# A change to a kernel

A Trainium2 kernel in raw Bass. Each change is traced through the code before it is run; then its result is given, and at the end why.

## The inputs

From the reference program:

~~~python
kernel_name = 'mk_xattn_ffn_d2_seqx_r4_a6fc45'
~~~

The reference program's inputs, by name, type and shape:

~~~text
x: float32 [16, 112, 256]
ctx_1024: float32 [16, 375, 256]
mask_BxSxS2_bk1: bool [16, 112, 375]
L0_xattn_Wq: float32 [16, 256, 16]
L0_xattn_bq: float32 [16, 16]
L0_xattn_Wk: float32 [16, 256, 16]
L0_xattn_bk: float32 [16, 16]
L0_xattn_Wv: float32 [16, 256, 16]
L0_xattn_bv: float32 [16, 16]
L0_xattn_Wo: float32 [256, 256]
L0_xattn_bo: float32 [256]
L0_ffn_w1: float32 [8, 256, 128]
L0_ffn_b1: float32 [8, 128]
L0_ffn_w2: float32 [8, 128, 256]
L0_ffn_b2: float32 [8, 256]
L0_ffn_centroids: float32 [8, 256]
L0_ffn_w_route: float32 [8, 256]
L1_xattn_Wq: float32 [256, 256]
L1_xattn_Wk: float32 [256, 256]
L1_xattn_Wv: float32 [256, 256]
L1_xattn_gru_wih: float32 [768, 256]
L1_xattn_gru_whh: float32 [768, 256]
L1_xattn_gru_bih: float32 [768]
L1_xattn_gru_bhh: float32 [768]
L1_xattn_slot_norm_w: float32 [256]
L1_xattn_input_norm_w: float32 [256]
L1_ffn_scale: float32 [256]
L1_ffn_centroids: float32 [8, 256]
L1_ffn_up_w: float32 [8, 256, 1024]
L1_ffn_down_w: float32 [8, 512, 256]
~~~

## The kernel

This version passes the check below. Parts that the changes do not touch are left out, as marked.

~~~python
import struct
from contextlib import ExitStack
import concourse.bass as bass
from concourse import mybir
F32 = mybir.dt.float32
F32R = mybir.dt.float32r
BF16 = mybir.dt.bfloat16
U8 = mybir.dt.uint8
U32 = mybir.dt.uint32
I32 = mybir.dt.int32
ALU = mybir.AluOpType
ACT = mybir.ActivationFunctionType
AX = mybir.AxisListType
def top_parts(value, count):
    parts = []
    for _ in range(count):
        part, = struct.unpack("<f", struct.pack("<I", struct.unpack("<I", struct.pack("<f", value))[0] & 0xFFFF0000))
# ... lines 18 to 20 left out
B, S, D, KEYS = 16, 112, 256, 375
P = 128
DC = D // P
H, DK = 16, 16
HC = P // DK
KT = 3
KP = KEYS // KT
HP = 32
E0, F0 = 8, 128
# ... lines 30 to 34 left out
NORM_EPS = 1e-12
# ... lines 36 to 45 left out
def norm_roots(pool, sig, wait, apart, mv, half, tmp, mean, roots, at):
    var = mv[:, :, 1]
    pool.sem_inc(apart.sem, 1)
    pool.tensor_scalar(tmp[:, 0, :], var, LN_EPS, None, ALU.add).then_inc(sig.sem, 1)
    pool.wait_ge(*wait(1))
    pool.sem_inc(apart.sem, 1)
    pool.tensor_tensor(roots[:, 0, at], tmp[:, 0, :], half, ALU.pow).then_inc(sig.sem, 1)
# ... lines 53 to 60 left out
    pool.tensor_scalar(tmp[:, 3, :], tmp[:, 2, :], RMS_EPS, None, ALU.add).then_inc(sig.sem, 1)
    pool.wait_ge(*wait(5))
    pool.sem_inc(apart.sem, 1)
    pool.tensor_tensor(roots[:, 1, at], tmp[:, 3, :], half, ALU.pow).then_inc(sig.sem, 1)
    pool.sem_inc(apart.sem, 1)
    pool.tensor_copy(mean[:, at], mv[:, :, 0]).then_inc(sig.sem, 1)
def phase_1(nc, ctx, a, t):
    def sb(name, shape, dt=F32):
        return ctx.enter_context(nc.sbuf_tensor(name, shape, dt))
    def psum(name, shape):
        return ctx.enter_context(nc.psum_tensor(name, shape, F32))
    def sem(name):
        return ctx.enter_context(nc.semaphore(name))
    x_all, ident, xnT_all, gates_all = t["x_all"], t["ident"], t["xnT_all"], t["gates"]
# ... lines 75 to 81 stand in the diff
    wo = sb("wo", [P, DC, D])
    bq = sb("bq", [P, DC])
    bk = sb("bk", [P, DC])
    bv = sb("bv", [P, DC])
    bo = sb("bo", [1, D])
    bvb = sb("bvb", [P, DC, P])
    bvo = sb("bvo", [P, D])
    b2 = sb("b2", [E0, D])
    cent = sb("cent", [E0, D])
    csq = sb("csq", [E0, D])
    cn = sb("cn", [E0, 3])
    cr = sb("cr", [P, DC, 2 * E0])
# ... lines 94 to 96 left out
    mhalf = sb("mhalf", [P, 1])
    rows32 = sb("rows32", [P, HP])
    shift = sb("shift", [P, 1])
    shiftq = sb("shiftq", [P, S], BF16)
# ... lines 101 to 107 stand in the diff
    maskf = [sb(f"maskf{i}", [S, KEYS]) for i in range(2)]
    ks = [[sb(f"k_{part}{i}", [P, DC, KW], F32R) for part in ("hi", "lo")] for i in range(2)]
    v = [sb(f"v{i}", [KP, KT, H * HP]) for i in range(2)]
    qT = sb("qT", [P, DC, S])
    qm = [sb(f"qm{p}", [P, DC, S]) for p in range(2)]
    qs = [[[sb(f"q_{part}{p}{i}", [P, DC, S], F32R) for part in ("hi", "lo")] for p in range(2)] for i in range(2)]
    mx = [sb(f"mx{i}", [S, H]) for i in range(2)]
    nmax = [sb(f"nmax{i}", [S, H]) for i in range(2)]
    esum = [sb(f"esum{i}", [S, H]) for i in range(2)]
    eT = sb("eT", [KP, ETQ, 4, KT * S])
    st, mv, rstd = sb("st", [S, 6]), sb("mv", [S, 2]), sb("rstd", [S, 2])
    xn, xnT = sb("xn", [S, D]), sb("xnT", [P, DC, S])
    rec, recx = sb("rec", [S, H]), sb("recx", [S, H, DK])
# ... lines 121 to 127 left out
    ex = rows[:S, 0:RING * KEYS].rearrange("p (r m) -> p r m", r=RING)
    sm = cols[:S, 0:RING * KEYS].rearrange("p (r m) -> p r m", r=RING)
    ps = psum("ps", [P, 4, 512])
    pt = psum("pt", [P, 2, 512])
    pf = psum("pf", [P, 2, 512])
    NW, NS = 5, 6
    w_in, s_in, x_in, rest_in, w2_in = (sem(n) for n in ("w_in", "s_in", "x_in", "rest_in", "w2_in"))
    loaded = [sem("loaded0"), sem("loaded1")]
    made, su_d, su_p, su_pe = sem("made"), sem("su_d"), sem("su_p"), sem("su_pe")
# ... lines 137 to 141 left out
    scored, masked, negd, exped, turned = sem("scored"), sem("masked"), sem("negd"), sem("exped"), sem("turned")
    c_act, c_dve = sem("c_act"), sem("c_dve")
    pf_pe = sem("pf_pe")
    oT_up, recd, recx_up = sem("oT_up"), sem("recd"), sem("recx_up")
    oTn_up, xa_up, stat2, root2, xn2_up = sem("oTn_up"), sem("xa_up"), sem("stat2"), sem("root2"), sem("xn2_up")
# ... lines 147 to 163 stand in the diff
        return {"f0": (xnT_up, b + 1), "f1": (q_ev, b + 1), "K0": (k_up, 2 * b + 1), "K1": (k_up, 2 * b + 2),
                "V0": (v_up, 2 * b + 1), "V1": (v_up, 2 * b + 2), "A0": (oT_up, 2 * b + 1), "A1": (oT_up, 2 * b + 2),
                "t0": (oTn_up, b + 1), "t1": (xa_up, b + 1), "t2": (xnT2_up, b + 1), "t3": (lg_up, b + 1),
                "t4": (gT_up, b + 1), "t5": (xb_up, b + 1), "u0": (su_d, 4), "u1": (su_d, 5)}[kind]
    def bank(kind, b):
        return pf[:, AT[kind, b] % 2, :]
# ... lines 170 to 176 stand in the diff
        return k % 4 // 2 * HC + 2 * j + k % 2
    def is_batch(b):
        return 0 <= b < B
    def is_quad(k):
        return 0 <= k < NQ
    block = ctx.enter_context(nc.Block())
    @block.sync
    def _(sp):
# ... lines 185 to 197 left out
        for dst, src in ((cent[:], a["cent"]),
                         (cr[:, :, E0:2 * E0], a["w_routeT"].rearrange("(c p) e -> p c e", p=P)),
                         (wo[:], a["wo"].rearrange("(c p) n -> p c n", p=P)),
                         (bv[:], a["bv"]),
                         (bo[:], a["bo"].rearrange("(o n) -> o n", o=1)),
                         (b2[:], a["b2"])):
            sp.dma_start(dst, src).then_inc(s_in, 16)
# ... lines 205 to 216 left out
    def _(pe):
# ... lines 218 to 222 left out
        def score(k):
# ... lines 224 to 228 left out
            if k:
                pe.wait_ge(masked, 4 * k)
# ... lines 231 to 233 left out
            for n, (x, y) in enumerate(passes):
                for j in range(4):
                    at = slice(j * HP, (j + 1) * HP)
                    m = pe.matmul(ps[:S, j, 0:KW], qs[par][p][x][at, c, :], ks[par][y][at, c, :],
# ... lines 238 to 240 left out
        def turn(k, j):
            i = 4 * k + j
            pe.wait_ge(exped, i + 1)
            if i >= 2:
                pe.wait_ge(*copied((i - 2) // 4, (i - 2) % 4))
            for kt in range(KT):
                m = pe.transpose(pt[:KP, j % 2, kt * S:(kt + 1) * S], ex[:, i % RING, kt * KP:(kt + 1) * KP], ident[:S, :S])
            m.then_inc(turned, 1)
        def turn_x(b):
            out = begin("f0", b)
            pe.wait_ge(xn_up, b + 1)
            for c in range(DC):
                m = pe.transpose(out[:, c * S:(c + 1) * S], xn[:, c * P:(c + 1) * P], ident[:S, :S])
            m.then_inc(pf_pe, 1)
        def queries(b):
            out = begin("f1", b)
            pe.wait_ge(xnT_up, b + 1)
            for o in range(DC):
                for c in range(DC):
                    m = pe.matmul(out[:, o * S:(o + 1) * S], wq[:, c, o * P:(o + 1) * P], xnT[:, c, :],
                                  start=(c == 0), stop=(c == DC - 1))
            m.then_inc(pf_pe, 1)
        def keys(b, o):
            out = begin(f"K{o}", b)
# ... lines 265 to 271 stand in the diff
            out = begin(f"V{n}", b)
# ... lines 273 to 279 stand in the diff
            out = begin(f"A{c}", b)
            k = 4 * b + 2 * c
            pe.wait_ge(v_up, 2 * b + 2)
            pe.wait_ge(*copied(k + 1, 2))
            pe.wait_ge(*copied(k + 1, 3))
            for p in range(2):
                for kt in range(KT):
                    for j in range(4):
                        h = head(k + p, j)
                        m = pe.matmul(out[j * HP:(j + 1) * HP, 0:S], v[b % 2][:, kt, h * HP:(h + 1) * HP],
                                      eT[:, (k + p) % ETQ, j, kt * S:(kt + 1) * S],
                                      start=(p == 0 and kt == 0), stop=(p == 1 and kt == KT - 1))
            m.then_inc(pf_pe, 1)
        def turn_sums(b):
            out = begin("t0", b)
            pe.wait_ge(recx_up, b + 1)
            for c in range(DC):
                m = pe.transpose(out[:, c * S:(c + 1) * S],
                                 recx[:, c * HC:(c + 1) * HC, :].rearrange("s h d -> s (h d)"), ident[:S, :S])
            m.then_inc(pf_pe, 1)
        def project(b):
            out = begin("t1", b)
# ... lines 302 to 305 left out
        def turn_x2(b):
            out = begin("t2", b)
            pe.wait_ge(xn2_up, b + 1)
            for c in range(DC):
                m = pe.transpose(out[:, c * S:(c + 1) * S], xn2[:, c * P:(c + 1) * P], ident[:S, :S])
            m.then_inc(pf_pe, 1)
        def logits(b):
            out = begin("t3", b)
            pe.wait_ge(xnT2_up, b + 1)
            pe.wait_ge(su_d, 5)
            for c in range(DC):
                m = pe.matmul(out[:S, 0:2 * E0], xnT_all[:, c, b * S:(b + 1) * S], cr[:, c, :],
                              start=(c == 0), stop=(c == DC - 1))
            m.then_inc(pf_pe, 1)
        def turn_gates(b):
            out = begin("t4", b)
            pe.wait_ge(gate_up, b + 1)
            pe.transpose(out[:E0, 0:S], gates_all[:, b, :], ident[:S, :S]).then_inc(pf_pe, 1)
        def gated_bias(b):
            out = begin("t5", b)
            pe.wait_ge(gT_up, b + 1)
            pe.matmul(out[:S, 0:D], gT[:, :], b2[:, :], start=True, stop=True).then_inc(pf_pe, 1)
        def bias_rows():
            out = begin("u0", 0)
            pe.wait_ge(s_in, 16 * NS)
            pe.wait_ge(su_d, 1)
            for c in range(DC):
                pe.matmul(out[:, 0:D], bvb[:, c, :], wo[:, c, :], start=(c == 0), stop=False)
            pe.matmul(out[:, 0:D], ones[0:1, :], bo[:, :], start=False, stop=True).then_inc(pf_pe, 1)
        def turn_centroids():
            out = begin("u1", 0)
            pe.wait_ge(su_d, 3)
            for c in range(DC):
                m = pe.transpose(out[:, c * E0:(c + 1) * E0], csq[:, c * P:(c + 1) * P], ident[:E0, :E0])
            m.then_inc(pf_pe, 1)
# ... lines 341 to 343 left out
        for k in PERIODS:
            b, r = k // 4, k % 4
            if is_quad(k):
                score(k)
            if is_quad(k - 1):
                turn(k - 1, 0)
# ... lines 350 to 403 stand in the diff
            if k >= ETQ:
                b_c = (k - ETQ) // 4, (k - ETQ) % 4 // 2
                act.wait_ge(*pf_done(f"A{b_c[1]}", b_c[0]))
            act.activation(eT[:, k % ETQ, j, :], pt[:KP, j % 2, 0:KT * S], ACT.Copy).then_inc(c_act, 1)
        def x_up(b):
            act.wait_ge(*pf_done("f0", b))
            act.activation(xnT[:, :, :].rearrange("p c s -> p (c s)"), bank("f0", b)[:, 0:DC * S], ACT.Copy).then_inc(xnT_up, 1)
        def keys_up(b, o):
            act.wait_ge(*pf_done(f"K{o}", b))
            if b >= 2:
                act.wait_ge(scored, 16 * (b - 1))
            act.activation(ks[b % 2][0][:, o, :], bank(f"K{o}", b)[:, 0:KW], ACT.Identity, bias=bk[:, o:o + 1]).then_inc(k_hi, 1)
        def values_up(b, n):
            act.wait_ge(*pf_done(f"V{n}", b))
            src, dst = bank(f"V{n}", b), v[b % 2]
            nt = 2 if n == 0 else 1
            to = dst[:, 2 * n:2 * n + nt, :].rearrange("k t (g q d) -> k (t g) q d", q=4, d=DK)[:, :, 0:4:3, :]
            act.activation(to, src[:KP, 0:nt * D].rearrange("k (g q d) -> k g q d", q=2, d=DK), ACT.Copy).then_inc(v_up, 1)
        def o_up(b, c):
            act.wait_ge(*pf_done(f"A{c}", b))
            if b:
                act.wait_ge(oTn_up, b)
            act.activation(oT[:, c, :], bank(f"A{c}", b)[:, 0:S], ACT.Copy).then_inc(oT_up, 1)
        def x2_up(b):
            act.wait_ge(*pf_done("t2", b))
            act.activation(xnT_all[:, :, b * S:(b + 1) * S], bank("t2", b)[:, 0:DC * S].rearrange("p (c s) -> p c s", c=DC),
                           ACT.Copy).then_inc(xnT2_up, 1)
        def gate_exp(b):
            act.wait_ge(gate_d, 4 * (b + 1))
            if b:
                act.wait_ge(gate_up, b)
            act.activation(eg[:], lgt[:], ACT.Exp, bias=ntop[:]).then_inc(gexp, 1)
        act.wait_ge(w_in, 16 * NW)
        for parts, whole in ((wks, wk), (wvs, wv)):
# ... lines 438 to 491 stand in the diff
            if b:
                dve.wait_ge(rooted, 2 * b)
            dve.bn_stats(st[:], x_all[:, b, :]).then_inc(stat, 1)
            dve.wait_ge(stat, 2 * b + 1)
            if b:
                dve.wait_ge(xn_up, b)
            dve.bn_aggr(mv[:], st[:]).then_inc(stat, 1)
        def queries_up(b):
            dve.wait_ge(*pf_done("f1", b))
            if b:
                dve.wait_ge(q_part, 2 * b)
            for c in range(DC):
                m = dve.tensor_scalar(qT[:, c, :], bank("f1", b)[:, c * S:(c + 1) * S], bq[:, c:c + 1], DK ** -0.5,
                                      ALU.add, ALU.mult)
            m.then_inc(q_ev, 1)
        def keys_lo(b, o):
            dve.wait_ge(k_hi, 2 * b + o + 1)
            dve.scalar_tensor_tensor(out=ks[b % 2][1][:, o, :], in0=bank(f"K{o}", b)[:, 0:KW], scalar=bk[:, o:o + 1],
                                     in1=ks[b % 2][0][:, o, :].bitcast(F32), op0=ALU.add, op1=ALU.subtract).then_inc(k_up, 1)
# ... lines 511 to 515 left out
        def normalise_o(b):
            dve.wait_ge(*pf_done("t0", b))
            dve.wait_ge(oT_up, 2 * b + 2)
            dve.tensor_tensor(oTn[:, :, :].rearrange("p c s -> p (c s)"), bank("t0", b)[:, 0:DC * S],
                              oT[:, :, :].rearrange("p c s -> p (c s)"), ALU.mult).then_inc(oTn_up, 1)
        def add_x(b):
            dve.wait_ge(*pf_done("t1", b))
            dve.wait_ge(biased, b + 1)
            dve.tensor_tensor(x_all[:, b, :], bank("t1", b)[:S, 0:D], x_all[:, b, :], ALU.add).then_inc(xa_up, 1)
            dve.wait_ge(xa_up, b + 1)
            dve.bn_stats(st2[:], x_all[:, b, :]).then_inc(stat2, 1)
            dve.wait_ge(stat2, 2 * b + 1)
            if b:
                dve.wait_ge(xn2_up, b)
            dve.bn_aggr(mv2[:], st2[:]).then_inc(stat2, 1)
        def choose(b):
            out = bank("t3", b)
            dve.wait_ge(*pf_done("t3", b))
            dve.tensor_copy(lg[:], out[:S, E0:2 * E0]).then_inc(gate_d, 1)
            dve.wait_ge(gate_d, 4 * b + 1)
            dve.wait_ge(root2, 6 * b + 6)
            dve.scalar_tensor_tensor(out=lgt[:], in0=out[:S, 0:E0], scalar=rs2[:, 5:6], in1=lg[:],
                                     op0=ALU.mult, op1=ALU.add).then_inc(lg_up, 1)
            dve.wait_ge(lg_up, b + 1)
            dve.max(top[:], lgt[:]).then_inc(gate_d, 1)
            dve.wait_ge(gate_d, 4 * b + 2)
            dve.tensor_scalar(ntop[:], top[:, 0:1], -1.0, None, ALU.mult).then_inc(gate_d, 1)
            dve.tensor_scalar(keep[:], lgt[:], top[:, 1:2], None, ALU.is_ge).then_inc(gate_d, 1)
        def gates(b):
            dve.wait_ge(gexp, b + 1)
            dve.tensor_tensor_reduce(ek[:], eg[:], keep[:], 1.0, 0.0, ALU.mult, ALU.add, gs[:]).then_inc(gate_c, 1)
            dve.wait_ge(gate_c, 2 * b + 1)
            dve.reciprocal(gr[:], gs[:]).then_inc(gate_c, 1)
            dve.wait_ge(gate_c, 2 * b + 2)
            dve.tensor_scalar(gates_all[:, b, :], ek[:], gr[:], None, ALU.mult).then_inc(gate_up, 1)
        def gates_up(b):
            dve.wait_ge(*pf_done("t4", b))
            dve.tensor_copy(gT[:], bank("t4", b)[:E0, 0:S]).then_inc(gT_up, 1)
        def add_bias(b):
            dve.wait_ge(*pf_done("t5", b))
            dve.tensor_tensor(x_all[:, b, :], bank("t5", b)[:S, 0:D], x_all[:, b, :], ALU.add).then_inc(xb_up, 1)
        dve.wait_ge(made, 5)
        dve.tensor_reduce(rows32[:], ident[:].rearrange("p (j r) -> p r j", j=4), AX.X, ALU.add).then_inc(made, 1)
        dve.wait_ge(made, 8)
        dve.tensor_reduce(hpar[:], hmask[:].rearrange("p (j q) -> p q j", q=2), AX.X, ALU.add).then_inc(made, 1)
        for n, part in enumerate(SHIFT):
            if n == 0:
                dve.tensor_scalar(shift[:], rows32[:, 0:1], part, None, ALU.mult).then_inc(shifted, 1)
            else:
                dve.wait_ge(shifted, n)
                dve.scalar_tensor_tensor(out=shift[:], in0=rows32[:, n:n + 1], scalar=part, in1=shift[:],
                                         op0=ALU.mult, op1=ALU.add).then_inc(shifted, 1)
        dve.wait_ge(shifted, 3)
        dve.tensor_copy(shiftq[:], shift[:, 0:1].to_broadcast([P, S])).then_inc(made, 1)
        dve.wait_ge(x_in, 16)
        stats(0)
        stats(1)
        for n, (parts, whole) in enumerate(((wks, wk), (wvs, wv))):
            dve.wait_ge(w_hi, n + 1)
# ... lines 575 to 628 stand in the diff
            pool.wait_ge(rooted, 2 * b + 1)
            pool.tensor_tensor(rstd[:, 1:2], rstd[:, 0:1], mhalf[:S, :], ALU.pow).then_inc(rooted, 1)
            pool.wait_ge(rooted, 2 * b + 2)
            if b:
                pool.wait_ge(*pf_done("f0", b - 1))
            pool.tensor_scalar(xn[:], x_all[:, b, :], mv[:, 0:1], rstd[:, 1:2], ALU.subtract, ALU.mult).then_inc(xn_up, 1)
# ... lines 635 to 643 stand in the diff
        def convert(b):
            if b >= 2:
                pool.wait_ge(masked, 16 * (b - 1))
            pool.tensor_copy(maskf[b % 2][:], mask8[b % 2][:]).then_inc(conv, 1)
        def bias(b):
            pool.wait_ge(xn_up, b + 1)
            pool.wait_ge(su_d, 4)
            pool.tensor_tensor(x_all[:, b, :], x_all[:, b, :], bvo[:S, :], ALU.add).then_inc(biased, 1)
        def queries(b):
# ... lines 653 to 665 left out
        def spread(b):
            pool.wait_ge(recd, b + 1)
            if b:
                pool.wait_ge(*pf_done("t0", b - 1))
            pool.tensor_copy(recx[:], rec[:, :].unsqueeze(2).to_broadcast([S, H, DK])).then_inc(recx_up, 1)
        def normalise2(b):
# ... lines 672 to 674 left out
            pool.tensor_scalar(rs2[:, 0:1], mv2[:, 1:2], LN_EPS, None, ALU.add).then_inc(root2, 1)
            pool.wait_ge(root2, 6 * b + 1)
            pool.tensor_tensor(rs2[:, 1:2], rs2[:, 0:1], mhalf[:S, :], ALU.pow).then_inc(root2, 1)
            pool.wait_ge(root2, 6 * b + 2)
            if b:
                pool.wait_ge(*pf_done("t2", b - 1))
# ... lines 681 to 685 left out
            pool.tensor_scalar(rs2[:, 4:5], rs2[:, 3:4], float(D), NORM_EPS ** 2, ALU.mult, ALU.max).then_inc(root2, 1)
            pool.wait_ge(root2, 6 * b + 5)
            pool.tensor_tensor(rs2[:, 5:6], rs2[:, 4:5], mhalf[:S, :], ALU.pow).then_inc(root2, 1)
# ... lines 689 to 691 left out
        pool.memset(mhalf[:], -0.5).then_inc(made, 1)
# ... lines 693 to 695 left out
        pool.wait_ge(made, 6)
        pool.affine_select(out=hmask[:], in_=hmask[:], compare_op=ALU.is_ge, fill=0.0, base=0,
                           pattern=[[-DK, HC]], channel_multiplier=1).then_inc(made, 1)
# ... lines 699 to 705 stand in the diff
        normalise(0)
        for par in range(2):
            m = pool.memset(v[par][:], 0.0)
# ... lines 709 to 723 stand in the diff
                    split(b + 1)
            elif r == 1:
# ... lines 726 to 740 stand in the diff
        return ctx.enter_context(nc.sbuf_tensor(name, shape, dt))
    def sem(name, per=1):
        return Sig(ctx.enter_context(nc.semaphore(name)), per)
    x_all, xnT_all, gates_all, w1, b1, w2 = (t[k] for k in ("x_all", "xnT_all", "gates", "w1", "b1", "w2"))
    LAG, RING = 2, 4
    passes = ((0, 0), (0, 1), (1, 0))
    w1s = [sb(f"w1_{part}", [P, DC, E0 * F0], F32R) for part in ("hi", "lo")]
    w2s = [sb(f"w2_{part}", [P, E0, D], F32R) for part in ("hi", "lo")]
    xs = [sb(f"xnT_{part}", [P, DC, B * S], F32R) for part in ("hi", "lo")]
    hid = sb("hid", [P, 2, GN])
    hs = [sb(f"hid_{part}", [P, RING, GN], F32R) for part in ("hi", "lo")]
    ph = ctx.enter_context(nc.psum_tensor("ph", [P, 2, 512], F32))
    py = ctx.enter_context(nc.psum_tensor("py", [P, 2, GB, D], F32))
# ... lines 754 to 760 left out
    st, mv, mhalf = sb("p2_st", [S, GB, 6]), sb("p2_mv", [S, GB, 2]), sb("mhalf2", [S, 1])
# ... lines 762 to 776 left out
    squared = sem("squared", GB * KT)
# ... lines 778 to 786 left out
    def _(sp):
        def load(b, par):
            sp.dma_start(rows[:, par], a["ctx"][b].rearrange("(t p) d -> p t d", p=KP)).then_inc(rows_in[par].sem, 16)
# ... lines 790 to 793 left out
        with sp.Fori(1, B // 2) as j:
            for par in range(2):
                sp.wait_ge(squared.sem, (2 * j + par - 1) * KT)
# ... lines 797 to 842 left out
    def _(act):
        def body(g, first):
            for e in range(E0):
# ... lines 846 to 848 left out
                act.activation(hid[:, e % 2, :], ph[:, e % 2, 0:GN], ACT.Gelu, bias=b1[:, e:e + 1]).then_inc(gelud.sem, 1)
# ... lines 850 to 858 left out
        def square(g, j, first):
            i, kt = j // KT, j % KT
# ... lines 861 to 866 left out
            act.activation(sqr[:], rows[:, i % 2, kt, :], ACT.Square, accum_out=rsq[:, j:j + 1]).then_inc(squared.sem, 1)
# ... lines 868 to 876 left out
    def _(dve):
        def body(g, first):
            for e in range(E0):
                dve.wait_ge(*expert(g, e + 1))
                for i in range(GB):
# ... lines 882 to 884 left out
                    dve.scalar_tensor_tensor(out=x, in0=py[:S, e % 2, i, :], scalar=gates_all[:, g * GB + i, e:e + 1],
                                             in1=x, op0=ALU.mult, op1=ALU.add).then_inc(added.sem, 1)
# ... lines 887 to 896 left out
        hi, lo = wg
# ... lines 898 to 912 left out
        dve.tensor_tensor(t["brz"][:], bih[:, 0:4], bhh[:, 0:4], ALU.add).then_inc(su.sem, 1)
# ... lines 914 to 920 left out
    def _(pool):
# ... lines 922 to 939 left out
        def row_roots(g):
            at = bass.ds(g * GB * KT, GB * KT)
            pool.wait_ge(*squared(g, GB * KT))
            pool.sem_inc(apart.sem, 1)
            pool.tensor_scalar(rms[:], rsq[:], 1.0 / D, RMS_EPS, ALU.mult, ALU.add).then_inc(rooted.sem, 1)
            pool.wait_ge(*rooted(g, 1))
            pool.sem_inc(apart.sem, 1)
            pool.tensor_tensor(t["row_root"][:, at], rms[:], half_k[:, 0:1].to_broadcast([KP, GB * KT]), ALU.pow).then_inc(rooted.sem, 1)
# ... lines 948 to 955 left out
        pool.memset(mhalf[:], -0.5).then_inc(halved.sem, 1)
# ... lines 957 to 977 left out
def context_loads(sp, a, b, cx, cT, i, c_in):
    for kt in range(KT):
        sp.dma_start(cx[:, i, kt, 0:D], a["ctx"][b, kt * KP:(kt + 1) * KP, :]).then_inc(c_in.sem, 16)
    sp.dma_start(cT[:, i], a["ctxT"][b].rearrange("(c p) m -> p c m", p=P)).then_inc(c_in.sem, 16)
def phase_3(nc, ctx, a, t):
    def sb(name, shape, dt=F32):
        return ctx.enter_context(nc.sbuf_tensor(name, shape, dt))
# ... lines 985 to 1002 left out
    mhalf = sb("mhalf3", [P, 1])
# ... lines 1004 to 1006 left out
    hs = [[sb(f"h_{part}{g}", [P, DC, GN], F32R) for part in ("hi", "lo")] for g in range(2)]
    us = [[sb(f"u_{part}{g}", [P, DC, GN], F32R) for part in ("hi", "lo")] for g in range(2)]
# ... lines 1009 to 1024 left out
    made = Sig(ctx.enter_context(nc.semaphore("x_made")))
    blanked = Sig(ctx.enter_context(nc.semaphore("x_blank")))
    apart = Sig(ctx.enter_context(nc.semaphore("x_apart")))
    c_in = [t["c_in0"], sem("c_in1", 16 * (KT + 1) * GB, "sp")]
# ... lines 1029 to 1099 left out
    def _(sp):
# ... lines 1101 to 1108 left out
        sp.dma_start(t["rows_by_place"].rearrange("(t p) d -> p t d", p=P),
                     blank[:, :].unsqueeze(1).to_broadcast([P, MT, PLACE_ROW])).then_inc(t["zeroed"].sem, 16)
# ... lines 1111 to 1231 left out
    def _(act):
        def do(what, i, n, K):
# ... lines 1234 to 1261 left out
            elif what == "g" and STEP[i] in AT_A:
                kind, c = STEP[i]
                ps = pg[:, i % 2, 0:GN]
                if kind == "xn":
                    act.wait_ge(*at(d_g, K, 8 * n + 5 + c))
                    act.wait_ge(*at(d_h, K, 2 * n))
                    act.activation(nn[:, c, :], hh[:, c, :], ACT.Tanh, bias=bih[:, 4 + c:5 + c]).then_inc(a_g.sem, 1)
                else:
# ... lines 1270 to 1272 left out
                    act.activation(dst[:, c, :], ps, ACT.Tanh, scale=0.5, bias=brz[:, col:col + 1]).then_inc(a_g.sem, 1)
# ... lines 1274 to 1285 left out
    def _(dve):
        def do(what, i, n, K):
# ... lines 1288 to 1295 left out
            elif what == "SS":
                dve.wait_ge(*at(pe_ss, K, n - 1))
                dve.wait_ge(*at(p_r, K, n - 2))
                dve.tensor_scalar(ms[:], pa[:S, 0, D + DC * S:D + DC * S + GB], 1.0 / D, RMS_EPS, ALU.mult, ALU.add).then_inc(d_ss.sem, 1)
# ... lines 1300 to 1303 left out
            elif what == "S":
# ... lines 1305 to 1308 left out
                dve.tensor_reduce(nm[:, i, :], pc[:KP, i % 2, 0:KT * S].rearrange("p (t s) -> p t s", t=KT),
                                  AX.X, ALU.max, negate=True).then_inc(d_m.sem, 1)
                dve.wait_ge(*at(d_m, K, 2 * k - 1))
                dve.tensor_tensor(nb[:, i, :], nm[:, i, :], kr[g][:, i * KT:(i + 1) * KT], ALU.mult).then_inc(d_m.sem, 1)
            elif what == "N":
# ... lines 1314 to 1316 left out
                dve.tensor_tensor(er[:, i, :], er[:, i, :], kr[g][:, i * KT:(i + 1) * KT], ALU.mult).then_inc(d_e.sem, 1)
# ... lines 1318 to 1320 left out
            elif what == "U":
                dve.wait_ge(*at(pe_u, K, k))
                dve.tensor_scalar(uk[:, i % 2, 0:1], pu[:S, i % 2, D:D + 1], SLOT_EPS, None, ALU.add).then_inc(d_u.sem, 1)
# ... lines 1324 to 1328 left out
            elif what == "X":
# ... lines 1330 to 1333 left out
                hi, lo = (part[:, :, i * S:(i + 1) * S] for part in us[g])
                dve.tensor_copy(hi, full).then_inc(d_xh.sem, 1)
                dve.wait_ge(*at(d_xh, K, k))
                dve.tensor_tensor(lo, full, hi.bitcast(F32), ALU.subtract).then_inc(d_x.sem, 1)
            elif what == "g":
                kind, c = STEP[i]
                ps = pg[:, i % 2, 0:GN]
                if kind == "hn":
                    dve.wait_ge(*at(pe_g, K, 8 * n + i + 1))
                    dve.tensor_scalar(hh[:, c, :], ps, bhh[:, 4 + c:5 + c], 0.5, ALU.add, ALU.mult).then_inc(d_g.sem, 1)
                elif kind == "xn":
# ... lines 1345 to 1347 left out
                    dve.tensor_tensor(hh[:, c, :], ps, hh[:, c, :], ALU.add).then_inc(d_g.sem, 1)
            elif what == "R":
                dve.wait_ge(*at(d_g, K, 8 * n + i + 1))
                dve.wait_ge(*at(a_g, K, 6 * n + 1 + i))
                dve.scalar_tensor_tensor(out=hh[:, i, :], in0=tr[:, i, :], scalar=1.0, in1=hh[:, i, :],
                                         op0=ALU.add, op1=ALU.mult).then_inc(d_g.sem, 1)
            elif what == "H":
                state(n, i, K, hT[g])
            elif what == "fin":
                for j in range(GB):
                    x = x_all[:, (2 * K + g) * GB + j, :]
                    dve.wait_ge(*at(pe_f, K, g * GB + j + 1))
                    dve.tensor_tensor(x, pu[:S, j % 2, 0:D], x, ALU.add).then_inc(d_f.sem, 1)
# ... lines 1361 to 1369 left out
        def state(n, c, K, new):
            dve.wait_ge(*at(p_d, K, 2 * n + c + 1))
            dve.wait_ge(*at(a_g, K, 6 * n + 4 + 2 * c))
            dve.scalar_tensor_tensor(out=tz[:, c, :], in0=tz[:, c, :], scalar=1.0, in1=df[:, c, :],
                                     op0=ALU.add, op1=ALU.mult).then_inc(d_g.sem, 1)
            dve.wait_ge(*at(d_g, K, 8 * n + 7 + c))
            dve.wait_ge(*at(p_lo, K, DC * (n + 1)))
            dve.scalar_tensor_tensor(out=new[:, c, :], in0=tz[:, c, :], scalar=0.5, in1=nn[:, c, :],
                                     op0=ALU.mult, op1=ALU.add).then_inc(d_h.sem, 1)
        iterations(dve, "dve", do)
    @block.gpsimd
    def _(pool):
        def do(what, i, n, K):
# ... lines 1383 to 1400 left out
            elif what == "SS":
                pool.wait_ge(*at(d_ss, K, n - 1))
                pool.wait_ge(*at(a_q, K, n * GB))
                pool.tensor_tensor(rinv[:], ms[:], mhalf[:S, 0:1].to_broadcast([S, GB]), ALU.pow).then_inc(p_r.sem, 1)
# ... lines 1405 to 1409 left out
        def low(n, c, K):
            pool.wait_ge(*at(a_hi, K, DC * n + c + 1))
            hi, lo = hs[n % 2]
            pool.tensor_tensor(lo[:, c, :], hT[n % 2][:, c, :], hi[:, c, :].bitcast(F32), ALU.subtract).then_inc(p_lo.sem, 1)
# ... lines 1414 to 1419 left out
def phase_4(nc, ctx, a, t, out):
    def sb(name, shape, dt=F32):
        return ctx.enter_context(nc.sbuf_tensor("e_" + name, shape, dt))
# ... lines 1423 to 1431 left out
    RING = 4
# ... lines 1433 to 1436 left out
    ny, csq = sb("ny", [S, E1]), sb("csq4", [P, DC, E1])
    onesf, onesb = sb("onesf", [P, S]), sb("onesb", [S, S], BF16)
    before = sb("before", [S, S], BF16)
# ... lines 1440 to 1466 left out
    pt, pd = psum("pt4", [P, 512]), psum("pd4", [P, 512])
    ph = psum("ph4", [P, 2, 2, 512])
    pz, py = psum("pz4", [P, 512]), psum("py4", [P, 512])
    xbank = [pt, py]
    s_in, u_in = sem("s_in"), sem("u_in")
# ... lines 1472 to 1497 left out
    def _(sp):
        sp.dma_start(scale[:], a["scale"].to_broadcast([S, D])).then_inc(s_in.sem, 16)
        sp.dma_start(cT1[:], a["centT"].rearrange("(c p) e -> p c e", p=P)).then_inc(s_in.sem, 16)
# ... lines 1501 to 1521 left out
    def _(pe):
# ... lines 1523 to 1527 left out
        def turn_x(b, par):
            pe.wait_ge(nrm.sem, b + 3)
            pe.wait_ge(tup.sem, b + 1)
            for c in range(DC):
                m = pe.transpose(xbank[par][:, c * S:(c + 1) * S], xn[:, par, c * P:(c + 1) * P], ident[:S, :S])
            m.then_inc(tpd.sem, 1)
# ... lines 1534 to 1552 left out
        def turn(j, i, q, first):
            pe.wait_ge(x_in[q].sem, 16 * (i + 1))
            if not first:
                pe.wait_ge(t_up.sem, j)
            else:
                pe.wait_ge(dotd.sem, B)
            for c in range(DC):
                m = pe.transpose(pt[:, c * P:(c + 1) * P], xt[:, q, c * P:(c + 1) * P], ident[:, :])
            m.then_inc(t_pe.sem, 1)
# ... lines 1562 to 1636 left out
    def _(dve):
        dve.wait_ge(s_in.sem, 32)
        dve.tensor_tensor(csq[:], cT1[:], cT1[:], ALU.mult).then_inc(v.sem, 1)
# ... lines 1640 to 1697 left out
        dve.tensor_tensor(rank[:], pd[:S, 0:BE].rearrange("s (b e) -> s b e", b=B), rank[:], ALU.add).then_inc(chosen.sem, 1)
# ... lines 1699 to 1701 left out
        dve.tensor_tensor(rank[:], rank[:], first[:, :].unsqueeze(1).to_broadcast([S, B, E1]), ALU.add).then_inc(chosen.sem, 1)
# ... lines 1703 to 1712 left out
        def turned(j, par, first):
# ... lines 1714 to 1781 left out
        def sb(c, name, shape, dt=F32):
            return c.enter_context(nc.sbuf_tensor(name, shape, dt))
# ... lines 1784 to 1799 left out
            t.update({"gates": sb(slots, "gates", [S, B, E0]), "b1": sb(slots, "b1", [P, E0])})
# ... lines 1801 to 1804 left out
            t.update({name: [sb(slots, f"{name}_{part}", [P, DC, 3 * D], F32R) for part in ("hi", "lo")] for name in ("wg", "wh")})
# ... lines 1806 to 1854 left out
~~~

## The check

Each version is built for the chip and then run in the instruction-level simulator with its race detector on. The run must end, and the outputs must be finite and agree with the reference within bounds. A version can fail by a data race, a semaphore race, a deadlock, NaN or inf, wrong values, a read of memory that it has not written, or a refusal by the build. The simulator fills memory that was never written with NaN and refuses most reads of bytes that still belong to an earlier tile.

## Change 1, to the kernel above

~~~diff
--- before.py
+++ after.py
@@ -75,7 +75,7 @@
     NQ = 4 * B
     KW = KEYS + KEYS % 2
     RING = 8
-    ETQ = 3
+    ETQ = 4
     wq = sb("wq", [P, DC, D])
     wk = sb("wk", [P, DC, D])
     wv = sb("wv", [P, DC, D])
@@ -101,7 +101,7 @@
     onesk = sb("onesk", [P, KW], BF16)
     passes = ((0, 0), (0, 1), (1, 0))
     ctxT = [sb(f"ctxT{i}", [P, DC, KEYS]) for i in range(2)]
-    ctxs = [sb(f"ctx_{part}", [P, DC, KW], F32R) for part in ("hi", "lo")]
+    ctxs = [[sb(f"ctx_{part}{i}", [P, DC, KW], F32R) for part in ("hi", "lo")] for i in range(2)]
     wks = [sb(f"wk_{part}", [P, DC, D], F32R) for part in ("hi", "lo")]
     wvs = [sb(f"wv_{part}", [P, DC, D], F32R) for part in ("hi", "lo")]
     mask8 = [sb(f"mask8_{i}", [S, KEYS], U8) for i in range(2)]
@@ -147,17 +147,17 @@
     xnT2_up, lg_up, gate_d, gexp, gate_up = sem("xnT2_up"), sem("lg_up"), sem("gate_d"), sem("gexp"), sem("gate_up")
     gT_up, xb_up = sem("gT_up"), sem("xb_up")
     q_half, gate_c, shifted = sem("q_half"), sem("gate_c"), sem("shifted")
-    ORDER = ((("f0", 1), ("t3", -2), ("A1", -1)),
-             (("f1", 1), ("t0", -1), ("K0", 1), ("t1", -1)),
-             (("t4", -2), ("A0", 0), ("t5", -2)),
-             (("K1", 1), ("V0", 1), ("V1", 1), ("t2", -1)))
-    PERIODS = range(-4, NQ + 8)
+    ORDER = ((("f1", 1), ("t2", -1), ("K1", 0), ("t5", -2)),
+             (("A1", -1), ("V0", 0), ("t3", -1)),
+             (("t0", -1), ("V1", 0), ("f0", 2), ("t1", -1)),
+             (("K0", 1), ("A0", 0), ("t4", -1)))
+    PERIODS = range(-6, NQ + 8)
     USES = []
     for k0 in PERIODS:
         for kind0, off0 in ORDER[k0 % 4]:
             if 0 <= k0 // 4 + off0 < B:
                 USES.append((kind0, k0 // 4 + off0))
-            if (kind0, k0) == ("f0", 0):
+            if (kind0, k0) == ("V0", 1):
                 USES += [("u0", 0), ("u1", 0)]
     AT = {u: i for i, u in enumerate(USES)}
     def evacuated(kind, b):
@@ -170,7 +170,7 @@
     def pf_done(kind, b):
         return pf_pe, AT[kind, b] + 1
     def copied(k, j):
-        return (c_act, 3 * k + j + 1) if j < 3 else (c_dve, k + 1)
+        return (c_act, 2 * k + j + 1) if j < 2 else (c_dve, 2 * k + j - 1)
     def quad(k):
         return k // 4, k % 4 // 2, k % 2
     def head(k, j):
@@ -265,7 +265,7 @@
             pe.wait_ge(c_split, 2 * b + 2)
             terms = [(c, *xy) for c in range(DC) for xy in passes]
             for i, (c, x, y) in enumerate(terms):
-                m = pe.matmul(out[:, 0:KW], wks[x][:, c, o * P:(o + 1) * P], ctxs[y][:, c, :],
+                m = pe.matmul(out[:, 0:KW], wks[x][:, c, o * P:(o + 1) * P], ctxs[b % 2][y][:, c, :],
                               start=(i == 0), stop=(i == len(terms) - 1))
             m.then_inc(pf_pe, 1)
         def values(b, n):
@@ -273,7 +273,7 @@
             for kt in ((0, 1) if n == 0 else (2,)):
                 terms = [(c, *xy) for c in range(DC) for xy in passes]
                 for i, (c, x, y) in enumerate(terms):
-                    m = pe.matmul(out[:KP, kt % 2 * D:(kt % 2 + 1) * D], ctxs[x][:, c, kt * KP:(kt + 1) * KP],
+                    m = pe.matmul(out[:KP, kt % 2 * D:(kt % 2 + 1) * D], ctxs[b % 2][x][:, c, kt * KP:(kt + 1) * KP],
                                   wvs[y][:, c, :], start=(i == 0), stop=(i == len(terms) - 1))
             m.then_inc(pf_pe, 1)
         def attend(b, c):
@@ -350,54 +350,56 @@
                 turn(k - 1, 1)
             if r == 0:
                 if is_batch(b + 1):
-                    turn_x(b + 1)
-                if b == 0:
-                    bias_rows()
-                    turn_centroids()
-                if is_batch(b - 2):
-                    logits(b - 2)
+                    queries(b + 1)
+                if is_batch(b - 1):
+                    turn_x2(b - 1)
             elif r == 1:
+                if is_batch(b - 1):
+                    attend(b - 1, 1)
+            elif r == 2:
+                if is_batch(b - 1):
+                    turn_sums(b - 1)
+                if is_batch(b):
+                    values(b, 1)
+            else:
                 if is_batch(b + 1):
-                    queries(b + 1)
-            elif r == 3:
-                if is_batch(b + 1):
-                    keys(b + 1, 1)
-                    values(b + 1, 0)
+                    keys(b + 1, 0)
             if is_quad(k - 1):
                 turn(k - 1, 2)
                 turn(k - 1, 3)
             if r == 0:
+                if is_batch(b):
+                    keys(b, 1)
+                if is_batch(b - 2):
+                    gated_bias(b - 2)
+            elif r == 1:
+                if is_batch(b):
+                    values(b, 0)
+                if b == 0:
+                    bias_rows()
+                    turn_centroids()
                 if is_batch(b - 1):
-                    attend(b - 1, 1)
-            elif r == 1:
-                if is_batch(b - 1):
-                    turn_sums(b - 1)
-                if is_batch(b + 1):
-                    keys(b + 1, 0)
+                    logits(b - 1)
+            elif r == 2:
+                if is_batch(b + 2):
+                    turn_x(b + 2)
                 if is_batch(b - 1):
                     project(b - 1)
-            elif r == 2:
-                if is_batch(b - 2):
-                    turn_gates(b - 2)
+            else:
                 if is_batch(b):
                     attend(b, 0)
-                if is_batch(b - 2):
-                    gated_bias(b - 2)
-            else:
-                if is_batch(b + 1):
-                    values(b + 1, 1)
                 if is_batch(b - 1):
-                    turn_x2(b - 1)
+                    turn_gates(b - 1)
     @block.scalar
     def _(act):
         def exp(k, j):
             i, h, par = 4 * k + j, head(k, j), k // 4 % 2
-            act.wait_ge(negd, i + 1)
+            act.wait_ge(negd, i // 2 + 1)
             if i >= RING:
                 act.wait_ge(turned, i - RING + 1)
             if j == 0 and k % 4 == 0 and k // 4 >= 2:
                 act.wait_ge(recd, k // 4 - 1)
-            act.activation(ex[:, i % RING, :], sm[:, i % RING, :], ACT.Exp, bias=nmax[par][:, h:h + 1],
+            act.activation(ex[:, i % RING, :], sm[:, i % RING, :], ACT.Exp, bias=nmax[par][:, i % H:i % H + 1],
                            accum_out=esum[par][:, h:h + 1]).then_inc(exped, 1)
         def copy(k, j):
             act.wait_ge(turned, 4 * k + j + 1)
@@ -438,54 +440,53 @@
             act.activation(parts[0][:], whole[:], ACT.Copy).then_inc(w_hi, 1)
         for k in PERIODS:
             b, r = k // 4, k % 4
+            if r == 0 and is_batch(b - 1):
+                o_up(b - 1, 0)
+            if r == 1 and is_batch(b - 1):
+                x2_up(b - 1)
+            if r == 1 and is_batch(b):
+                keys_up(b, 1)
+            if r == 2 and is_batch(b):
+                values_up(b, 0)
+            if r == 3 and is_batch(b + 2):
+                x_up(b + 2)
             if is_quad(k - 1):
                 copy(k - 1, 0)
                 copy(k - 1, 1)
-            if r == 0 and is_batch(b + 1):
-                x_up(b + 1)
-            if r == 1 and is_batch(b - 2):
-                gate_exp(b - 2)
-            if r == 2 and k >= 0 and is_batch(b + 1):
-                keys_up(b + 1, 0)
-            if r == 1 and k < 0:
-                keys_up(0, 0)
-            if r == 3 and is_batch(b + 1):
-                keys_up(b + 1, 1)
             if is_quad(k):
                 exp(k, 0)
                 exp(k, 1)
-            if is_quad(k - 1):
-                copy(k - 1, 2)
+            if r == 1 and is_batch(b - 1):
+                o_up(b - 1, 1)
+            if r == 2 and is_batch(b):
+                values_up(b, 1)
             if r == 3 and is_batch(b + 1):
-                values_up(b + 1, 0)
+                keys_up(b + 1, 0)
             if is_quad(k):
                 exp(k, 2)
                 exp(k, 3)
-            if r == 0 and is_batch(b - 1):
-                o_up(b - 1, 1)
-            if r == 2 and is_batch(b):
-                o_up(b, 0)
-            if r == 3:
-                if is_batch(b + 1):
-                    values_up(b + 1, 1)
-                if is_batch(b - 1):
-                    x2_up(b - 1)
+            if r == 2 and is_batch(b - 1):
+                gate_exp(b - 1)
     @block.vector
     def _(dve):
         def mask_max(k, j):
-            i, h, par = 4 * k + j, head(k, j), k // 4 % 2
+            i, par = 4 * k + j, k // 4 % 2
             dve.wait_ge(scored, i + 1)
             if i % 16 == 0:
                 dve.wait_ge(conv, k // 4 + 1)
             if i >= RING:
                 dve.wait_ge(exped, i - RING + 1)
             dve.tensor_tensor_reduce(sm[:, i % RING, :], ps[:S, j, 0:KEYS], maskf[par][:], 1.0, -3.4028234e38, ALU.mult, ALU.max,
-                                     mx[par][:, h:h + 1]).then_inc(masked, 1)
-        def copy(k):
-            dve.wait_ge(turned, 4 * k + 4)
+                                     mx[par][:, i % H:i % H + 1]).then_inc(masked, 1)
+        def negate(k, j):
+            i, par = 4 * k + j, k // 4 % 2
+            dve.wait_ge(masked, i + 2)
+            dve.tensor_scalar(nmax[par][:, i % H:i % H + 2], mx[par][:, i % H:i % H + 2], -1.0, None, ALU.mult).then_inc(negd, 1)
+        def copy(k, j):
+            dve.wait_ge(turned, 4 * k + j + 1)
             if k >= ETQ:
                 dve.wait_ge(*pf_done(f"A{(k - ETQ) % 4 // 2}", (k - ETQ) // 4))
-            dve.tensor_copy(eT[:, k % ETQ, 3, :], pt[:KP, 1, 0:KT * S]).then_inc(c_dve, 1)
+            dve.tensor_copy(eT[:, k % ETQ, j, :], pt[:KP, j % 2, 0:KT * S]).then_inc(c_dve, 1)
         def stats(b):
             if b == 2:
                 dve.wait_ge(rest_in, 16)
@@ -575,54 +576,51 @@
             dve.tensor_tensor(parts[1][:], whole[:], parts[0][:].bitcast(F32), ALU.subtract).then_inc(w_lo, 1)
         for k in PERIODS:
             b, r = k // 4, k % 4
+            if r == 0 and is_batch(b - 2):
+                gates_up(b - 2)
+            if r == 1 and is_batch(b - 2):
+                add_bias(b - 2)
+            if r == 2 and is_batch(b - 1):
+                choose(b - 1)
+            if r == 3 and is_batch(b - 1):
+                add_x(b - 1)
             if is_quad(k):
                 mask_max(k, 0)
                 mask_max(k, 1)
+                mask_max(k, 2)
+                negate(k, 0)
+                mask_max(k, 3)
             if r == 0 and is_batch(b - 1):
                 recip(b - 1)
-            if r == 1 and is_batch(b + 1):
+            if r == 3 and is_batch(b - 1):
+                gates(b - 1)
+            if is_quad(k):
+                negate(k, 2)
+            if r == 0 and is_batch(b + 1):
                 queries_up(b + 1)
-            if r == 1 and k < 0:
-                keys_lo(0, 0)
-            if r == 2 and k >= 0 and is_batch(b + 1):
+            if r == 1 and is_batch(b):
+                keys_lo(b, 1)
+            if is_quad(k - 1):
+                copy(k - 1, 2)
+                copy(k - 1, 3)
+            if r == 2 and is_batch(b - 1):
+                normalise_o(b - 1)
+            if r == 3 and is_batch(b + 1):
                 keys_lo(b + 1, 0)
-            if r == 3 and is_batch(b + 1):
-                keys_lo(b + 1, 1)
-            if is_quad(k):
-                mask_max(k, 2)
-                mask_max(k, 3)
-            if is_quad(k - 1):
-                copy(k - 1)
-            if r == 0:
-                if k == 0:
-                    dve.wait_ge(s_in, 16 * NS)
-                    dve.tensor_copy(bvb[:], bv[:, :].unsqueeze(2).to_broadcast([P, DC, P])).then_inc(su_d, 1)
-                    dve.tensor_tensor_reduce(csq[:], cent[:], cent[:], 1.0, 0.0, ALU.mult, ALU.add, cn[:, 0:1]).then_inc(su_d, 1)
-                    dve.wait_ge(su_p, 2)
-                    dve.tensor_scalar(csq[:], cent[:], cn[:, 2:3], None, ALU.mult).then_inc(su_d, 1)
-                    dve.wait_ge(*pf_done("u0", 0))
-                    dve.tensor_copy(bvo[:], bank("u0", 0)[:, 0:D]).then_inc(su_d, 1)
-                    dve.wait_ge(*pf_done("u1", 0))
-                    dve.tensor_copy(cr[:, :, 0:E0], bank("u1", 0)[:, 0:DC * E0].rearrange("p (c e) -> p c e", c=DC)).then_inc(su_d, 1)
-                if is_batch(b - 2):
-                    choose(b - 2)
-            elif r == 1:
-                if is_batch(b - 1):
-                    normalise_o(b - 1)
-                    add_x(b - 1)
-            elif r == 2:
-                if is_batch(b - 2):
-                    gates(b - 2)
-                    gates_up(b - 2)
-                    add_bias(b - 2)
-            elif is_batch(b + 3) and k >= 0 or k == -1:
-                stats(b + 3)
+            if r == 0 and k >= 0 and is_batch(b + 2):
+                stats(b + 2)
+            if k == 1:
+                dve.wait_ge(s_in, 16 * NS)
+                dve.tensor_copy(bvb[:], bv[:, :].unsqueeze(2).to_broadcast([P, DC, P])).then_inc(su_d, 1)
+                dve.tensor_tensor_reduce(csq[:], cent[:], cent[:], 1.0, 0.0, ALU.mult, ALU.add, cn[:, 0:1]).then_inc(su_d, 1)
+                dve.wait_ge(su_p, 2)
+                dve.tensor_scalar(csq[:], cent[:], cn[:, 2:3], None, ALU.mult).then_inc(su_d, 1)
+                dve.wait_ge(*pf_done("u0", 0))
+                dve.tensor_copy(bvo[:], bank("u0", 0)[:, 0:D]).then_inc(su_d, 1)
+                dve.wait_ge(*pf_done("u1", 0))
+                dve.tensor_copy(cr[:, :, 0:E0], bank("u1", 0)[:, 0:DC * E0].rearrange("p (c e) -> p c e", c=DC)).then_inc(su_d, 1)
     @block.gpsimd
     def _(pool):
-        def negate(k, j):
-            i, h, par = 4 * k + j, head(k, j), k // 4 % 2
-            pool.wait_ge(masked, i + 1)
-            pool.tensor_scalar(nmax[par][:, h:h + 1], mx[par][:, h:h + 1], -1.0, None, ALU.mult).then_inc(negd, 1)
         def normalise(b):
             pool.wait_ge(stat, 2 * b + 2)
             pool.tensor_scalar(rstd[:, 0:1], mv[:, 1:2], LN_EPS, None, ALU.add).then_inc(rooted, 1)
@@ -635,9 +633,9 @@
         def split(b):
             par = b % 2
             pool.wait_ge(loaded[par], 32 * (b // 2 + 1))
-            if b:
-                pool.wait_ge(*pf_done("V1", b - 1))
-            hi, lo = (part[:, :, 0:KEYS] for part in ctxs)
+            if b >= 2:
+                pool.wait_ge(*pf_done("V1", b - 2))
+            hi, lo = (part[:, :, 0:KEYS] for part in ctxs[par])
             pool.tensor_copy(hi, ctxT[par][:]).then_inc(c_split, 1)
             pool.wait_ge(c_split, 2 * b + 1)
             pool.tensor_tensor(lo, ctxT[par][:], hi.bitcast(F32), ALU.subtract).then_inc(c_split, 1)
@@ -699,7 +697,7 @@
         pool.wait_ge(made, 7)
         pool.affine_select(out=hmask[:], in_=hmask[:], compare_op=ALU.is_ge, fill=0.0, base=DK - 1,
                            pattern=[[DK, HC]], channel_multiplier=-1).then_inc(made, 1)
-        for part in ctxs:
+        for part in (*ctxs[0], *ctxs[1]):
             pool.memset(part[:, :, KEYS:KW].bitcast(F32), 0.0)
         pool.memset(onesk[:], 1.0)
         pool.wait_ge(made, 10)
@@ -709,15 +707,7 @@
         m.then_inc(made, 1)
         for k in PERIODS:
             b, r = k // 4, k % 4
-            if is_quad(k):
-                for j in range(4):
-                    negate(k, j)
             if r == 0:
-                if k == 0:
-                    pool.wait_ge(su_d, 2)
-                    pool.tensor_scalar(cn[:, 1:2], cn[:, 0:1], NORM_EPS ** 2, None, ALU.max).then_inc(su_p, 1)
-                    pool.wait_ge(su_p, 1)
-                    pool.tensor_tensor(cn[:, 2:3], cn[:, 1:2], mhalf[:E0, :], ALU.pow).then_inc(su_p, 1)
                 if is_batch(b - 1):
                     spread(b - 1)
                 if is_batch(b + 1):
@@ -726,15 +716,20 @@
                 if is_batch(b + 1):
                     queries(b + 1)
                 if k == 1:
+                    pool.wait_ge(su_d, 2)
+                    pool.tensor_scalar(cn[:, 1:2], cn[:, 0:1], NORM_EPS ** 2, None, ALU.max).then_inc(su_p, 1)
+                    pool.wait_ge(su_p, 1)
+                    pool.tensor_tensor(cn[:, 2:3], cn[:, 1:2], mhalf[:E0, :], ALU.pow).then_inc(su_p, 1)
                     bias(0)
                 if k >= 0 and is_batch(b + 1):
                     bias(b + 1)
             elif r == 2:
+                if is_batch(b + 1):
+                    convert(b + 1)
+            else:
                 if is_batch(b - 1):
                     normalise2(b - 1)
-                if is_batch(b + 1):
-                    convert(b + 1)
-            elif is_batch(b + 2):
+            if r == 1 and is_batch(b + 2):
                 normalise(b + 2)
 def phase_2(nc, ctx, a, t):
     def sb(name, shape, dt=F32):
~~~

### Trace

1. The hunks, in order.
 - `ETQ` 3 to 4: `eT` grows to four quad slots.
 - `ctxs` becomes two hi/lo pairs.
 - `ORDER` is rewritten, `PERIODS` starts at -6, and `u0`/`u1` follow `V0` at k0 = 1. This sets `AT`, the `pf` banks and the `pf_pe` counts.
 - `copied` splits 2/2 between `c_act` and `c_dve`.
 - `keys` and `values` read `ctxs[b % 2]`.
 - The PE period body is reordered; `exp` waits on `negd` at `i // 2 + 1` and reads `nmax` at column `i % H`.
 - The ACT period body is reordered.
 - `mask_max` uses column `i % H`; `negate` moves to DVE as column pairs; the DVE `copy` takes a `j`.
 - The DVE period body is reordered; the `su_d` block moves to k = 1.
 - Pool loses `negate`; `split` waits on `V1` of b-2; the memset covers four parts; the `su_p` block moves to k = 1, `normalise2` to r = 3 and `normalise` to r = 1.

2. Space. `eT` gains KT * S * 4 elements of 4 bytes = 5376 bytes, and `ctxs` gains 2 * 2 * 376 * 4 = 6016 bytes per partition. The total cannot be formed, because allocations are left out.

3. Does `ORDER` match the PE's issue order? For r = 0 the PE issues f1(b+1), t2(b-1), K1(b), t5(b-2). For r = 1 it issues A1(b-1), V0(b), u0, u1, t3(b-1). For r = 2 it issues t0(b-1), V1(b), f0(b+2), t1(b-1). For r = 3 it issues K0(b+1), A0(b), t4(b-1). All four agree with the tuple. The first uses are f0(0) at k = -6, f1(0) at -4, f0(1) at -2, K0(0) at -1, f1(1) at 0, and K1(0) at 0. The bank count is consistent.

4. Do `negd` and its columns agree? `negate(k, 0)` waits `masked >= 4k + 2` and `negate(k, 2)` waits `4k + 4`, each adding 1. `exp` with i = 4k or 4k+1 waits 2k+1; with 4k+2 or 4k+3 it waits 2k+2. Column `i % H` is the same in `mx`, `nmax` and the bias operand, while `esum` keeps `h`. A column is rewritten 32 scores later, and `mask_max` waits `exped` at i-7, so its old reader is finished. These counts agree.

5. Is `attend` still ordered after the ACT copies? Of the copy counts it waits only `copied(k + 1, 2)` and `copied(k + 1, 3)`, and both are now `c_dve`. Earlier in the PE's own stream, though, `turn(k+1, 2)` and `turn(k+1, 3)` wait `copied((i - 2) // 4, (i - 2) % 4)`, that is `copied(k+1, 0)` and `copied(k+1, 1)` on `c_act`. The ACT copies are therefore covered by `pe.wait_ge(*copied((i - 2) // 4, (i - 2) % 4))`.

6. Reuse of `eT` with four slots: quad k overwrites quad k-4. For k = 4 the copies wait `A0` of batch 0, issued at k = 3; the copies run in period 5. For k = 6 they wait `A1` of batch 0, issued in period 5; the copies run in period 7. Both orders are possible.

7. `ctxs` pairs: `split(2)` writes pair 0 and waits `pf_done("V1", 0)`. The readers of batch 0 run K0 at -1, K1 at 0, V0 at 1, V1 at 2, so V1 is the last. Both pad columns are cleared by `for part in (*ctxs[0], *ctxs[1])`.

8. The setup block at k = 1: DVE adds `su_d` 1 and 2, Pool at k = 1 waits `su_d` 2 and adds two to `su_p`, and DVE goes on to 3. PE's `u0` and `u1` need `su_d` 1 and 3. `u0` reuses K1(0)'s bank, evacuated by `keys_lo(0, 1)` earlier in DVE's period 1. `u1` reuses V0(0)'s bank, evacuated by `values_up(0, 0)` at ACT's period 2, which needs only V0 and the exps of period 1. No cycle is seen there. When `score(0)` waits for keys is in lines left out; a wait for `K0` alone would be met.

9. Now the tail chain of one batch, taken for batch 0. The data order is t0 (sums), t1 (project), `add_x`, `normalise2`, t2 (transpose), t3 (logits). The new places are:
 - `turn_sums(0)`: r = 2, b-1 = 0, so k = 6.
 - `project(0)`: end of k = 6.
 - `add_x(0)`: DVE r = 3, k = 7.
 - `normalise2(0)`: Pool r = 3, k = 7.
 - `turn_x2(0)`: PE r = 0 with `if is_batch(b - 1): turn_x2(b - 1)`, so k = 4.
 - `logits(0)`: k = 5; `choose(0)`: k = 6.
 Thus t2(0) stands before t1(0) on the PE. Under the old order t1(0) was at k = 5 and t2(0) at k = 7.

10. Can `turn_x2(0)` pass its wait at k = 4? It executes `pe.wait_ge(xn2_up, b + 1)` with b = 0, so it needs `xn2_up >= 1`. That count belongs to `normalise2(0)`; the line that adds it is left out, but the function works on `mv2`, through `pool.tensor_scalar(rs2[:, 0:1], mv2[:, 1:2], ...)`. `mv2` is written only by `dve.bn_aggr(mv2[:], st2[:])` in `add_x(0)`. `add_x(0)` begins with `dve.wait_ge(*pf_done("t1", b))`, and t1(0) is issued by the PE at the end of k = 6, after the stalled wait at k = 4. The PE waits for work that needs a later PE instruction.

11. Could another engine break the cycle? DVE reaches `choose(0)` at k = 6, before `add_x(0)` at k = 7, and there waits `pf_done("t3", 0)` and `root2 >= 6`. t3(0) is behind t2(0) on the PE, and `root2` comes from `normalise2(0)`, whose input comes from `add_x(0)` later in this same DVE queue. That is a second cycle. ACT's `x2_up(0)` at k = 5 waits t2(0) as well. TensorE's matmuls and transposes stay in program order per the Trainium skill's TensorE page (only weight loads are pulled ahead), so t1(0) cannot overtake the blocked wait.

12. Is there an earlier stop? Before k = 4 only batch 0's scores, projections and setup run, plus batch 1's early transposes. `queries(1)` on PE at k = 0 needs f0(1), done at k = -2, evacuated by `x_up(1)` at ACT r = 3, k = -5+4 = -1. `normalise(1)` runs on Pool at k = -3 with statistics made before the loop. `stats(2)` at k = 0 waits `rooted` 4, met by `normalise(1)`. `bias(0)` and `bias(1)` wait `su_d` 4, reached after `u0`. Nothing stops there.

13. Ranking: the t2-before-t1 placement stalls the PE in period 4 on every schedule, whatever the timings. Space is the only competing doubt, with a growth of 11392 bytes whose total is not printed. The softmax, copy and double-buffer parts close. The forecast is a hang, first at `turn_x2(0)`.

Verdict before the run: it deadlocks (chance of passing: 3 in 100).

### Result

The version deadlocked.

~~~text
DeadlockException: Deadlock detected!
simulate(): machine quiescent with 16 timeline(s) still parked — deadlock:
  Core 0: PL waits for DVE, DVE waits for PE, PE waits for PL.
  The program has branches, so an instruction said to be still to come may never run.
  Core 0: PL is stuck at I-8403 (TensorScalarPtr, kernel.py:626): stat (Sem117) is 6 and must be >= 8. DVE I-6264 (BNStats, kernel.py:495) would add 1, but comes 2 instruct
~~~

## Trying a fix

Step 10 found it. The PE stops at `turn_x2(0)` in period 4. DVE then lacks `turn(3, 2)`, so `stats(3)` stays behind the period's copies and `stat` stays at 6. `normalise(3)` waits for 8, ahead of `normalise2(0)`. The message is cut after "2 instruct".

~~~diff
--- before.py
+++ after.py
@@ -148,9 +148,9 @@
     gT_up, xb_up = sem("gT_up"), sem("xb_up")
     q_half, gate_c, shifted = sem("q_half"), sem("gate_c"), sem("shifted")
-    ORDER = ((("f1", 1), ("t2", -1), ("K1", 0), ("t5", -2)),
-             (("A1", -1), ("V0", 0), ("t3", -1)),
+    ORDER = ((("f1", 1), ("t2", -2), ("K1", 0), ("t5", -3)),
+             (("A1", -1), ("V0", 0), ("t3", -2)),
              (("t0", -1), ("V1", 0), ("f0", 2), ("t1", -1)),
-             (("K0", 1), ("A0", 0), ("t4", -1)))
-    PERIODS = range(-6, NQ + 8)
+             (("K0", 1), ("A0", 0), ("t4", -2)))
+    PERIODS = range(-6, NQ + 10)
     USES = []
     for k0 in PERIODS:
@@ -352,6 +352,6 @@
                 if is_batch(b + 1):
                     queries(b + 1)
-                if is_batch(b - 1):
-                    turn_x2(b - 1)
+                if is_batch(b - 2):
+                    turn_x2(b - 2)
             elif r == 1:
                 if is_batch(b - 1):
@@ -371,6 +371,6 @@
                 if is_batch(b):
                     keys(b, 1)
-                if is_batch(b - 2):
-                    gated_bias(b - 2)
+                if is_batch(b - 3):
+                    gated_bias(b - 3)
             elif r == 1:
                 if is_batch(b):
@@ -379,6 +379,6 @@
                     bias_rows()
                     turn_centroids()
-                if is_batch(b - 1):
-                    logits(b - 1)
+                if is_batch(b - 2):
+                    logits(b - 2)
             elif r == 2:
                 if is_batch(b + 2):
@@ -389,6 +389,6 @@
                 if is_batch(b):
                     attend(b, 0)
-                if is_batch(b - 1):
-                    turn_gates(b - 1)
+                if is_batch(b - 2):
+                    turn_gates(b - 2)
     @block.scalar
     def _(act):
@@ -443,6 +443,6 @@
             if r == 0 and is_batch(b - 1):
                 o_up(b - 1, 0)
-            if r == 1 and is_batch(b - 1):
-                x2_up(b - 1)
+            if r == 1 and is_batch(b - 2):
+                x2_up(b - 2)
             if r == 1 and is_batch(b):
                 keys_up(b, 1)
@@ -466,6 +466,6 @@
                 exp(k, 2)
                 exp(k, 3)
-            if r == 2 and is_batch(b - 1):
-                gate_exp(b - 1)
+            if r == 2 and is_batch(b - 2):
+                gate_exp(b - 2)
     @block.vector
     def _(dve):
@@ -577,10 +577,10 @@
         for k in PERIODS:
             b, r = k // 4, k % 4
-            if r == 0 and is_batch(b - 2):
-                gates_up(b - 2)
-            if r == 1 and is_batch(b - 2):
-                add_bias(b - 2)
-            if r == 2 and is_batch(b - 1):
-                choose(b - 1)
+            if r == 0 and is_batch(b - 3):
+                gates_up(b - 3)
+            if r == 1 and is_batch(b - 3):
+                add_bias(b - 3)
+            if r == 2 and is_batch(b - 2):
+                choose(b - 2)
             if r == 3 and is_batch(b - 1):
                 add_x(b - 1)
@@ -593,6 +593,6 @@
             if r == 0 and is_batch(b - 1):
                 recip(b - 1)
-            if r == 3 and is_batch(b - 1):
-                gates(b - 1)
+            if r == 3 and is_batch(b - 2):
+                gates(b - 2)
             if is_quad(k):
                 negate(k, 2)
~~~

`turn_x2(0)` moves to period 8, after `project(0)` in 6 and `normalise2(0)` in 7. Everything downstream moves by the same four periods, on all engines and in `ORDER`. Batch 15 now ends with `gated_bias` in 72 and `add_bias` in 73, so `NQ + 10` covers it. No space is added. The traced bank waits close at both ends; the left-out lines of `begin`, `score` and `recip`, and races that the hang hid, are the remaining risk. Chance of passing: 83 in 100.

The patched version passed the check.

The run confirms that moving the stages from t2 to `add_bias` one batch later ends the stall and that counts, banks and space hold; the patched version was not run on a chip. The patch cures the cycle. It gives up the change's earlier tail places and adds two periods. The bank forecast rested on left-out lines, among them `begin`, and no hunk was tested alone.

## Why change 1 failed

A wait must not need a later instruction of its own queue. The rule comes from the code, where each engine's stream runs in order. Before the change t1(0) stood in period 5, `normalise2(0)` in 6 and t2(0) in 7. A chip would hang too (not run); the Trainium skill's page on debugging hangs lists unsatisfiable waits as a cause.

The trace in hindsight. Steps 9 and 10 decided it: t2(0) in period 4 against t1(0) in 6 and `normalise2(0)` in 7.

Step 11 is false in "DVE reaches `choose(0)` at k = 6": DVE stops in period 4, before `stats(3)`. The second cycle named there is real in program order, and the patched version lacks it, with `choose(0)` in period 10 after `add_x(0)` in 7.

Step 12 is false in "only batch 0's scores, projections and setup run, plus batch 1's early transposes": f1(1) in period 0, f0(2) in 2 and K0(1) in 3 also run.

Steps 8 and 10 rested on left-out lines: the wait in `begin`, the keys wait in `score` and the line that adds to `xn2_up`. The first run settles that the space growth of 11392 bytes built and that nothing stopped earlier.

To carry over. When a software pipeline's stages move between periods, write down the period and queue of each stage of one batch's dependency chain, and check that no queue waits for a stage fed by its own later instruction.
